# adaLN transformer block with two causal attentions and a top-2 expert layer

A Trainium2 kernel in Tile, and a series of changes to it. Each change is traced through the code, then its result is given.

The figures here are for B = 2 batches of S = 2048 rows, so `NB` is 16 blocks and `NC` is 4 chunks. The kernel keeps `x_sb` in SBUF and runs three phases, each with its own pools: `phase_a` and `phase_b` are causal attentions, and `phase_c` is a softmax router with nine gated experts. In each attention a unit first finds row maxima (`maxima`) and then forms exponentials and weighted sums (`attend`); `interleave` emits the `attend` of one unit alongside the `maxima` of the next. TensorE does products and transposes into PSUM, ScalarE the table functions, VectorE reductions and evacuation, and GpSimd the modulation and residual products in SBUF. The tile framework orders all of this from the reads and writes of each tile, and a tile's slot is handed on only after every instruction that uses the tile.

## The inputs

The reference program's inputs, by name, type and shape:

~~~text
L0_attn_x: float32 [2, 2048, 256]
L0_attn_W: float32 [768, 256]
L0_attn_b: float32 [768]
L0_ffn_w_ln1: float32 [256]
L0_ffn_Wq: float32 [256, 1024]
L0_ffn_Wkva: float32 [256, 64]
L0_ffn_Wkvb: float32 [32, 512]
L0_ffn_Wo: float32 [1024, 256]
L0_ffn_w_ln2: float32 [256]
L0_ffn_Wgate: float32 [256, 8]
L0_ffn_expert_bias: float32 [8]
L0_ffn_Wg: float32 [8, 256, 128]
L0_ffn_Wu: float32 [8, 256, 128]
L0_ffn_Wd: float32 [8, 128, 256]
L0_ffn_sWg: float32 [1, 256, 128]
L0_ffn_sWu: float32 [1, 256, 128]
L0_ffn_sWd: float32 [1, 128, 256]
L0_c: float32 [2, 256]
L0_wmod: float32 [256, 1536]
~~~

## The kernel

This version passes the check below.

~~~python
from contextlib import ExitStack
import concourse.bass as bass
import concourse.tile as tile
from concourse import mybir
from concourse._compat import with_exitstack
from concourse.masks import make_identity
F32 = mybir.dt.float32
BF16 = mybir.dt.bfloat16
AF = mybir.ActivationFunctionType
ALU = mybir.AluOpType
AX = mybir.AxisListType
PSUM = bass.MemoryType.PSUM
P = 128
C = 256
KT = C // P
CH = 512
EPS = 1e-5
NEG = -1e30
H1, D1 = 16, 16
H2, NOPE, ROPE = 16, 32, 32
E = 8
NE = E + 1
def interleave(first, second):
    alive = [g for g in (first, second) if g is not None]
    while alive:
        for g in list(alive):
            try:
                next(g)
            except StopIteration:
                alive.remove(g)
@with_exitstack
def adaln_block(
    ctx: ExitStack,
    tc: tile.TileContext,
    x_in: bass.AP,
    c_t: bass.AP,
    wmod: bass.AP,
    wq1: bass.AP,
    wk1: bass.AP,
    wv1: bass.AP,
    bqk: bass.AP,
    bv1: bass.AP,
    w_ln1: bass.AP,
    wq2: bass.AP,
    wkva: bass.AP,
    wkvb: bass.AP,
    wo: bass.AP,
    w_ln2: bass.AP,
    wgate: bass.AP,
    ebias: bass.AP,
    wg: bass.AP,
    wu: bass.AP,
    wd: bass.AP,
    rope_tab: bass.AP,
    rope_perm: bass.AP,
    out: bass.AP,
):
    nc = tc.nc
    B, S, _ = x_in.shape
    NB = S // P
    NC = S // CH
    const = ctx.enter_context(tc.tile_pool(name="const", bufs=1))
    xpool = ctx.enter_context(tc.tile_pool(name="xpool", bufs=1))
    ps_sc = ctx.enter_context(tc.tile_pool(name="ps_sc", bufs=3, space=PSUM))
    ps_o = ctx.enter_context(tc.tile_pool(name="ps_o", bufs=1, space=PSUM))
    ps_mm = ctx.enter_context(tc.tile_pool(name="ps_mm", bufs=1, space=PSUM))
    def sc_tile(name):
        return ps_sc.tile([P, 2, CH], F32, tag="sc", name=name)
    def o_tile(name):
        return ps_o.tile([P, CH], F32, tag="o", name=name)
    def mm_tile(name):
        return ps_mm.tile([P, CH], F32, tag="mm", name=name)
    x_sb = []
    for b in range(B):
        xb = xpool.tile([P, NB, C], F32, tag=f"x{b}", name=f"x_sb{b}")
        for ch in range(NC):
            nc.sync.dma_start(
                out=xb[:, 4 * ch : 4 * ch + 4, :],
                in_=x_in[b, ch * CH : (ch + 1) * CH, :].rearrange("(n p) c -> p n c", p=P),
            )
        x_sb.append(xb)
    ident = const.tile([P, P], F32, name="ident")
    make_identity(nc, ident)
    identb = const.tile([P, P], BF16, name="identb")
    nc.vector.tensor_copy(identb, ident)
    maskb = const.tile([P, P], BF16, name="maskb")
    nc.gpsimd.memset(maskb, 0.0)
    nc.gpsimd.affine_select(
        out=maskb,
        in_=maskb,
        compare_op=ALU.is_ge,
        fill=NEG,
        base=0,
        pattern=[[-1, P]],
        channel_multiplier=1,
    )
    mod_b = const.tile([P, B, 3, C], F32, name="mod_b")
    def modulation(mod_a):
        with tc.tile_pool(name="modw", bufs=1) as mp:
            wmod_sb = mp.tile([P, KT, 6 * C], F32, name="wmod_sb")
            nc.scalar.dma_start(out=wmod_sb, in_=wmod.rearrange("(t p) n -> p t n", p=P))
            ct = mp.tile([P, KT, B], F32, name="ct")
            nc.scalar.dma_start(out=ct, in_=c_t.rearrange("(t p) b -> p t b", p=P))
            sct = mp.tile([P, KT, B], F32, name="sct")
            nc.scalar.activation(sct, ct, AF.Silu)
            scb = mp.tile([P, KT, B, P], F32, name="scb")
            nc.vector.tensor_copy(scb, sct.unsqueeze(3).to_broadcast([P, KT, B, P]))
            for b in range(B):
                for n in range(3):
                    ps = mm_tile(f"mod_ps{b}_{n}")
                    for t in range(KT):
                        nc.tensor.matmul(
                            ps,
                            lhsT=scb[:, t, b, :],
                            rhs=wmod_sb[:, t, n * CH : (n + 1) * CH],
                            start=(t == 0),
                            stop=(t == KT - 1),
                        )
                    for i in range(2):
                        m = 2 * n + i
                        dst = (mod_a if m < 3 else mod_b)[:, b, m % 3, :]
                        src = ps[:, i * C : (i + 1) * C]
                        if m % 3 == 1:
                            nc.vector.tensor_scalar_add(dst, src, 1.0)
                        else:
                            nc.vector.tensor_copy(dst, src)
                for md in (mod_a, mod_b):
                    gate = md[:, b, 2, :]
                    sgn = mp.tile([P, C], F32, tag="sgn", name=f"sgn{b}")
                    mag = mp.tile([P, C], F32, tag="mag", name=f"mag{b}")
                    nc.vector.tensor_scalar(sgn, gate, 0.0, 2.0, ALU.is_ge, ALU.mult)
                    nc.vector.tensor_scalar_add(sgn, sgn, -1.0)
                    nc.vector.scalar_tensor_tensor(mag, gate, -1.0, gate, ALU.mult, ALU.max)
                    nc.vector.tensor_scalar_max(mag, mag, 0.25)
                    nc.vector.tensor_mul(gate, sgn, mag)
    def stats(pool, src, what, rms=False):
        bn = pool.tile([P, NB, 6], F32, tag="bn", name=f"bn_{what}")
        mv = pool.tile([P, NB, 2], F32, tag="mv", name=f"mv_{what}")
        for n in range(NB):
            nc.vector.bn_stats(bn[:, n, :], src[:, n, :])
            nc.vector.bn_aggr(mv[:, n, :], bn[:, n, :])
        r = pool.tile([P, NB], F32, tag="rstd", name=f"r_{what}")
        v = pool.tile([P, NB], F32, tag="var", name=f"v_{what}")
        t = pool.tile([P, NB], F32, tag="newton", name=f"t_{what}")
        if rms:
            nc.vector.tensor_mul(v, mv[:, :, 0], mv[:, :, 0])
            nc.vector.tensor_add(v, v, mv[:, :, 1])
            nc.vector.tensor_scalar_add(v, v, EPS)
        else:
            nc.vector.tensor_scalar_add(v, mv[:, :, 1], EPS)
        nc.scalar.activation(r, v, AF.Sqrt)
        nc.vector.reciprocal(r, r)
        nc.vector.tensor_mul(t, r, r)
        nc.vector.tensor_mul(t, t, v)
        nc.vector.tensor_scalar(t, t, -0.5, 1.5, ALU.mult, ALU.add)
        nc.vector.tensor_mul(r, r, t)
        return mv, r
    def rows(ap, n):
        return ap.unsqueeze(1).to_broadcast([P, n, ap.shape[1]])
    def modulated(dst, src, mv, r, md, b, ch):
        for i in range(4):
            n = 4 * ch + i
            nc.vector.tensor_scalar(
                dst[:, i, :], src[:, n, :], mv[:, n, 0:1], r[:, n : n + 1], ALU.subtract, ALU.mult
            )
        nc.gpsimd.tensor_mul(dst, dst, rows(md[:, b, 1, :], 4))
        nc.gpsimd.tensor_add(dst, dst, rows(md[:, b, 0, :], 4))
    def transposed(src, what):
        ps = sc_tile(f"tr_{what}")
        for t in range(KT):
            for i in range(4):
                nc.tensor.transpose(
                    ps[:, t, i * P : (i + 1) * P], src[:, i, t * P : (t + 1) * P], ident
                )
        return ps
    def normalised(src, pool, what):
        x, r, ch = src
        xn = pool.tile([P, 4, C], F32, tag="xn", name=f"xn_{what}")
        for i in range(4):
            n = 4 * ch + i
            nc.scalar.activation(xn[:, i, :], x[:, n, :], AF.Copy, scale=r[:, n : n + 1])
        return transposed(xn, what)
    def phase_a():
        with ExitStack() as es:
            wp = es.enter_context(tc.tile_pool(name="a_w", bufs=1))
            mod_a = wp.tile([P, B, 3, C], F32, name="mod_a")
            modulation(mod_a)
            wq_sb = wp.tile([P, KT, 4 * P], F32, name="wq_sb")
            wk_sb = wp.tile([P, KT, 4 * P], F32, name="wk_sb")
            wv_sb = wp.tile([P, KT, C], F32, name="wv_sb")
            bqk_sb = wp.tile([P, 8], F32, name="bqk_sb")
            bv_sb = wp.tile([P, C], F32, name="bv_sb")
            nc.scalar.dma_start(out=wq_sb, in_=wq1.rearrange("(t p) n -> p t n", p=P))
            nc.scalar.dma_start(out=wk_sb, in_=wk1.rearrange("(t p) n -> p t n", p=P))
            nc.scalar.dma_start(out=wv_sb, in_=wv1.rearrange("(t p) n -> p t n", p=P))
            nc.scalar.dma_start(out=bqk_sb, in_=bqk)
            nc.scalar.dma_start(out=bv_sb, in_=bv1.partition_broadcast(P))
            n_mt = 2
            mts = []
            for i in range(n_mt):
                mt = wp.tile([P, 4, P], F32, name=f"mt{i}")
                nc.vector.memset(mt, 0.0)
                mts.append(mt)
            big = es.enter_context(tc.tile_pool(name="a_big", bufs=1))
            work = es.enter_context(tc.tile_pool(name="a_work", bufs=2))
            small = es.enter_context(tc.tile_pool(name="a_small", bufs=4))
            ppool = es.enter_context(tc.tile_pool(name="a_p", bufs=4))
            def prologue(b):
                xb = x_sb[b]
                mv, r = stats(work, xb, f"a{b}")
                hT = big.tile([P, KT, S], F32, tag="hT", name=f"hT{b}")
                for ch in range(NC):
                    hn = work.tile([P, 4, C], F32, tag="hn", name=f"hn{b}_{ch}")
                    modulated(hn, xb, mv, r, mod_a, b, ch)
                    ps = transposed(hn, f"a{b}_{ch}")
                    nc.scalar.copy(hT[:, :, ch * CH : (ch + 1) * CH], ps)
                    gh = work.tile([P, 4, C], F32, tag="gh", bufs=1, name=f"gh{b}_{ch}")
                    nc.gpsimd.tensor_mul(gh, hn, rows(mod_a[:, b, 2, :], 4))
                    xs = xb[:, 4 * ch : 4 * ch + 4, :]
                    nc.gpsimd.tensor_add(xs, xs, gh)
                v1 = big.tile([P, NB, 8, 3, D1], F32, tag="v1", name=f"v1_{b}")
                nc.gpsimd.memset(v1[:, :, :, 1, :], 1.0)
                for ch in range(NC):
                    ps = sc_tile(f"v_ps{b}_{ch}")
                    for i in range(4):
                        n = 4 * ch + i
                        for t in range(KT):
                            nc.tensor.matmul(
                                ps[:, i // 2, (i % 2) * C : (i % 2 + 1) * C],
                                lhsT=hT[:, t, n * P : (n + 1) * P],
                                rhs=wv_sb[:, t, :],
                                start=(t == 0),
                                stop=(t == KT - 1),
                            )
                    for i in range(4):
                        nc.vector.tensor_add(
                            v1[:, 4 * ch + i, :, 0::2, :],
                            ps[:, i // 2, (i % 2) * C : (i % 2 + 1) * C].rearrange(
                                "p (m h d) -> p m h d", h=2, d=D1
                            ),
                            bv_sb.rearrange("p (m h d) -> p m h d", h=2, d=D1),
                        )
                qk = []
                for g in range(4):
                    pair = []
                    for s, (w, nm) in enumerate(((wq_sb, "q"), (wk_sb, "k"))):
                        t_sb = big.tile([P, S], F32, tag=f"{nm}T", bufs=4, name=f"{nm}T{b}_{g}")
                        for c2 in range(0, NC, 2):
                            ps = sc_tile(f"{nm}_ps{b}_{g}_{c2}")
                            m = min(2, NC - c2)
                            for i in range(m):
                                cs = slice((c2 + i) * CH, (c2 + i + 1) * CH)
                                for t in range(KT):
                                    nc.tensor.matmul(
                                        ps[:, i, :],
                                        lhsT=w[:, t, g * P : (g + 1) * P],
                                        rhs=hT[:, t, cs],
                                        start=(t == 0),
                                        stop=(t == KT - 1),
                                    )
                            dst = t_sb[:, c2 * CH : (c2 + m) * CH]
                            src = ps[:, 0:m, :].rearrange("p a n -> p (a n)")
                            bias = bqk_sb[:, 4 * s + g : 4 * s + g + 1]
                            if s == 0:
                                nc.vector.tensor_scalar_add(dst, src, bias)
                            else:
                                nc.scalar.activation(dst, src, AF.Identity, bias=bias)
                        pair.append(t_sb)
                    qk.append(pair)
                return v1, qk
            def maxima(u, unit, q1a):
                b, g, qc, (v1, qk) = unit
                qT, kT = qk[g]
                mt = mts[u % n_mt]
                for qi in range(4):
                    qb = 4 * qc + qi
                    mp = small.tile([P, 4, NC], F32, tag="mpart", name=f"mp{u}_{qi}")
                    for kc in range(qc + 1):
                        diag = kc == qc
                        w = (qi + 1) * P if diag else CH
                        for hp in range(2):
                            ps = sc_tile(f"s1_{u}_{qi}_{kc}_{hp}")
                            for j in range(2):
                                r0 = 32 * (2 * hp + j)
                                nc.tensor.matmul(
                                    ps[:, j, 0:w],
                                    lhsT=qT[r0 : r0 + 32, qb * P : (qb + 1) * P],
                                    rhs=kT[r0 : r0 + 32, kc * CH : kc * CH + w],
                                    start=True,
                                    stop=not diag,
                                )
                            if diag:
                                for j in range(2):
                                    nc.tensor.matmul(
                                        ps[:, j, w - P : w],
                                        lhsT=identb,
                                        rhs=maskb,
                                        start=False,
                                        stop=True,
                                    )
                            nc.vector.tensor_reduce(
                                mp[:, 2 * hp : 2 * hp + 2, kc], ps[:, :, 0:w], AX.X, ALU.max
                            )
                            yield
                    nc.vector.tensor_reduce(
                        mt[:, qi, 16::32], mp[:, :, 0 : qc + 1], AX.X, ALU.max, negate=True
                    )
                ps = mm_tile(f"mt_ps{u}")
                for qi in range(4):
                    nc.tensor.transpose(ps[:, qi * P : (qi + 1) * P], mt[:, qi, :], ident)
                nc.vector.tensor_add(q1a, ps, qT[:, qc * CH : (qc + 1) * CH])
            def attend(u, unit, q1a):
                b, g, qc, (v1, qk) = unit
                kT = qk[g][1]
                vf = v1.rearrange("p n m s d -> p n (m s d)")
                o = o_tile(f"o{u}")
                nkb = 4 * (qc + 1)
                late = []
                def weigh():
                    kb, hp, off, pt = late.pop(0)
                    for j in range(2):
                        hh = 2 * hp + j
                        c0 = (2 * g + hp) * 3 * D1 + j * D1
                        nc.tensor.matmul(
                            o[32 * hh : 32 * hh + 32, off:CH],
                            lhsT=vf[:, kb, c0 : c0 + 2 * D1],
                            rhs=pt[:, j, 0 : CH - off],
                            start=(kb == 0),
                            stop=(kb == nkb - 1),
                        )
                for kb in range(nkb):
                    off = max(0, kb - 4 * qc) * P
                    w = CH - off
                    for hp in range(2):
                        ps = sc_tile(f"s2_{u}_{kb}_{hp}")
                        diag = kb >= 4 * qc
                        for j in range(2):
                            r0 = 32 * (2 * hp + j)
                            nc.tensor.matmul(
                                ps[:, j, 0:w],
                                lhsT=kT[r0 : r0 + 32, kb * P : (kb + 1) * P],
                                rhs=q1a[r0 : r0 + 32, off:CH],
                                start=True,
                                stop=not diag,
                            )
                        if diag:
                            for j in range(2):
                                nc.tensor.matmul(
                                    ps[:, j, 0:P], lhsT=maskb, rhs=identb, start=False, stop=True
                                )
                        pt = ppool.tile([P, 2, CH], F32, tag="p", name=f"p{u}_{kb}_{hp}")
                        nc.scalar.activation(pt[:, :, 0:w], ps[:, :, 0:w], AF.Exp)
                        late.append((kb, hp, off, pt))
                        if len(late) > 2:
                            weigh()
                        yield
                while late:
                    weigh()
                osb = work.tile([P, CH], F32, tag="osb", name=f"osb{u}")
                nc.vector.tensor_copy(osb, o)
                ps = mm_tile(f"ot{u}")
                for qi in range(4):
                    nc.tensor.transpose(
                        ps[:, qi * P : (qi + 1) * P], osb[:, qi * P : (qi + 1) * P], ident
                    )
                p4 = ps.rearrange("p (m s d) -> p m s d", s=4, d=D1)
                rs = small.tile([P, 8, 2, 1], F32, tag="rs", name=f"rs{u}")
                nc.vector.reciprocal(rs, p4[:, :, 1:3, 0:1])
                at = work.tile([P, 8, 2, D1], F32, tag="at", name=f"at{u}")
                nc.vector.tensor_mul(at, p4[:, :, 0::3, :], rs.to_broadcast([P, 8, 2, D1]))
                cs = slice(64 * g, 64 * g + 64)
                at3 = at.rearrange("p (n m) h d -> p n (m h d)", n=4)
                nc.gpsimd.tensor_mul(at3, at3, rows(mod_a[:, b, 2, cs], 4))
                xs = x_sb[b][:, 4 * qc : 4 * qc + 4, cs]
                nc.gpsimd.tensor_add(xs, xs, at3)
            pending, u = None, 0
            for b in range(B):
                made = prologue(b)
                for g in range(4):
                    for qc in range(NC):
                        unit = (b, g, qc, made)
                        q1a = work.tile([P, CH], F32, tag="q1a", name=f"q1a{u}")
                        interleave(pending, maxima(u, unit, q1a))
                        pending = attend(u, unit, q1a)
                        u += 1
                interleave(pending, None)
                pending = None
    def phase_b(x2s):
        with ExitStack() as es:
            wp = es.enter_context(tc.tile_pool(name="b_w", bufs=1))
            wq_sb = wp.tile([P, KT, 8 * P], F32, name="wq2_sb")
            wa_sb = wp.tile([P, KT, 64], F32, name="wkva_sb")
            wb_sb = wp.tile([32, H2 * NOPE], F32, name="wkvb_sb")
            wo_sb = wp.tile([P, 4, C], F32, name="wo_sb")
            w1_sb = wp.tile([P, KT], F32, name="w_ln1_sb")
            tab = wp.tile([P, S], F32, name="rope_tab_sb")
            perm = wp.tile([P, 64], F32, name="rope_perm_sb")
            nc.sync.dma_start(out=wa_sb, in_=wkva.rearrange("(t p) n -> p t n", p=P))
            nc.sync.dma_start(out=w1_sb, in_=w_ln1.rearrange("(t p) -> p t", p=P))
            nc.sync.dma_start(out=tab, in_=rope_tab)
            nc.sync.dma_start(out=perm, in_=rope_perm)
            nc.sync.dma_start(out=wb_sb, in_=wkvb)
            nc.sync.dma_start(out=wq_sb, in_=wq2.rearrange("(t p) n -> p t n", p=P))
            nc.sync.dma_start(out=wo_sb, in_=wo.rearrange("(g p) n -> p g n", p=P))
            kps = []
            for i in range(2):
                kp = wp.tile([97, S], F32, name=f"kp{i}")
                nc.vector.memset(kp[96:97, :], 1.0)
                kps.append(kp)
            n_q = 2
            qps = []
            for i in range(n_q):
                qp = wp.tile([97, 2, CH], F32, name=f"qp{i}")
                nc.vector.memset(qp[32:64, 0, :], 0.0)
                nc.vector.memset(qp[0:32, 1, :], 0.0)
                qps.append(qp)
            v2s = []
            for i in range(2):
                v2 = wp.tile([P, NB, 2, 3, NOPE], F32, name=f"v2_{i}")
                nc.gpsimd.memset(v2[:, :, :, 1, :], 1.0)
                v2s.append(v2)
            big = es.enter_context(tc.tile_pool(name="b_big", bufs=1))
            work = es.enter_context(tc.tile_pool(name="b_work", bufs=2))
            one = es.enter_context(tc.tile_pool(name="b_one", bufs=1))
            small = es.enter_context(tc.tile_pool(name="b_small", bufs=4))
            ppool = es.enter_context(tc.tile_pool(name="b_p", bufs=3))
            def prologue(b):
                xb, x2 = x_sb[b], x2s[b]
                mv, r = stats(one, xb, f"b{b}")
                for ch in range(NC):
                    modulated(x2[:, 4 * ch : 4 * ch + 4, :], xb, mv, r, mod_b, b, ch)
                _, r = stats(one, x2, f"r{b}", rms=True)
                xnT = big.tile([P, KT, S], F32, tag="xnT", name=f"xnT{b}")
                lat = big.tile([32, S], F32, tag="lat", name=f"lat{b}")
                for ch in range(NC):
                    cs = slice(ch * CH, (ch + 1) * CH)
                    ps = normalised((x2, r, ch), one, f"b{b}_{ch}")
                    for t in range(KT):
                        nc.vector.tensor_scalar_mul(xnT[:, t, cs], ps[:, t, :], w1_sb[:, t : t + 1])
                    ps = sc_tile(f"lat_ps{b}_{ch}")
                    for t in range(KT):
                        for r0, c0 in ((0, 0), (64, 32)):
                            nc.tensor.matmul(
                                ps[r0 : r0 + 32, 0, :],
                                lhsT=wa_sb[:, t, c0 : c0 + 32],
                                rhs=xnT[:, t, cs],
                                start=(t == 0),
                                stop=(t == KT - 1),
                            )
                    nc.scalar.copy(lat[:, cs], ps[0:32, 0, :])
                    rot = work.tile([P, CH], F32, tag="rot", name=f"krot{b}_{ch}")
                    nc.scalar.copy(rot[64:96, :], ps[64:96, 0, :])
                    nc.tensor.matmul(
                        ps[0:32, 1, :], lhsT=perm[64:96, 0:32], rhs=rot[64:96, :], start=True, stop=True
                    )
                    t2 = work.tile([P, CH], F32, tag="t2", name=f"kt2_{b}_{ch}")
                    nc.vector.tensor_mul(t2[64:96, :], ps[0:32, 1, :], tab[0:32, cs])
                    nc.gpsimd.tensor_mul(rot[64:96, :], rot[64:96, :], tab[64:96, cs])
                    for kp in kps:
                        nc.gpsimd.tensor_add(kp[64:96, cs], rot[64:96, :], t2[64:96, :])
                return xnT, lat
            def values(g, lat, v2):
                for n8 in range(0, NB, 8):
                    ps = sc_tile(f"v2_ps{g}_{n8}")
                    m = min(8, NB - n8)
                    for i in range(m):
                        n = n8 + i
                        nc.tensor.matmul(
                            ps[:, i // 4, (i % 4) * P : (i % 4 + 1) * P],
                            lhsT=lat[:, n * P : (n + 1) * P],
                            rhs=wb_sb[:, g * P : (g + 1) * P],
                            start=True,
                            stop=True,
                        )
                    nc.scalar.copy(
                        v2.rearrange("p n m s d -> p (n m) s d")[:, 2 * n8 : 2 * (n8 + m), 0::2, :],
                        ps.rearrange("p a (n s d) -> p (a n) s d", s=2, d=NOPE)[:, 0 : 2 * m, :, :],
                    )
            def keys(pr, lat, kp):
                for c2 in range(0, NC, 2):
                    ps = sc_tile(f"k2_ps{pr}_{c2}")
                    m = min(2, NC - c2)
                    for i in range(m):
                        cs = slice((c2 + i) * CH, (c2 + i + 1) * CH)
                        nc.tensor.matmul(
                            ps[0:64, i, :],
                            lhsT=wb_sb[:, pr * 64 : pr * 64 + 64],
                            rhs=lat[:, cs],
                            start=True,
                            stop=True,
                        )
                    nc.vector.tensor_copy(
                        kp[0:64, c2 * CH : (c2 + m) * CH],
                        ps[0:64, 0:m, :].rearrange("p a n -> p (a n)"),
                    )
            def queries(u, pr, qc, xnT, qp):
                cs = slice(qc * CH, (qc + 1) * CH)
                ps = sc_tile(f"q2_ps{u}")
                for t in range(KT):
                    nc.tensor.matmul(
                        ps[:, 0, :],
                        lhsT=wq_sb[:, t, pr * P : (pr + 1) * P],
                        rhs=xnT[:, t, cs],
                        start=(t == 0),
                        stop=(t == KT - 1),
                    )
                rot = work.tile([P, CH], F32, tag="rot", name=f"qrot{u}")
                nc.scalar.copy(rot[64:128, :], ps[64:128, 0, :])
                nc.vector.tensor_copy(qp[0:32, 0, :], ps[0:32, 0, :])
                nc.vector.tensor_copy(qp[32:64, 1, :], ps[32:64, 0, :])
                nc.tensor.matmul(
                    ps[0:64, 1, :], lhsT=perm[64:128, :], rhs=rot[64:128, :], start=True, stop=True
                )
                t2 = work.tile([P, CH], F32, tag="t2", name=f"qt2_{u}")
                nc.vector.tensor_mul(t2[64:128, :], ps[0:64, 1, :], tab[0:64, cs])
                nc.gpsimd.tensor_mul(rot[64:128, :], rot[64:128, :], tab[64:128, cs])
                nc.gpsimd.tensor_add(qp[64:96, 0, :], rot[64:96, :], t2[64:96, :])
                nc.vector.tensor_add(qp[64:96, 1, :], rot[96:128, :], t2[96:128, :])
            def maxima(u, unit):
                b, pr, qc, xnT, lat, v2, kp, y = unit
                qp = qps[u % n_q]
                if qc == 0:
                    if pr % 2 == 0:
                        values(pr // 2, lat, v2)
                    keys(pr, lat, kp)
                queries(u, pr, qc, xnT, qp)
                yield
                mx = small.tile([P, 4, 2], F32, tag="mx", name=f"mx{u}")
                for qi in range(4):
                    mp = small.tile([P, 2, NC], F32, tag="mpart", name=f"mpb{u}_{qi}")
                    for kc in range(qc + 1):
                        diag = kc == qc
                        w = (qi + 1) * P if diag else CH
                        ps = sc_tile(f"t1_{u}_{qi}_{kc}")
                        for j in range(2):
                            nc.tensor.matmul(
                                ps[:, j, 0:w],
                                lhsT=qp[0:96, j, qi * P : (qi + 1) * P],
                                rhs=kp[0:96, kc * CH : kc * CH + w],
                                start=True,
                                stop=not diag,
                            )
                        if diag:
                            for j in range(2):
                                nc.tensor.matmul(
                                    ps[:, j, w - P : w],
                                    lhsT=identb,
                                    rhs=maskb,
                                    start=False,
                                    stop=True,
                                )
                        nc.vector.tensor_reduce(mp[:, :, kc], ps[:, :, 0:w], AX.X, ALU.max)
                        yield
                    nc.vector.tensor_reduce(
                        mx[:, qi, :], mp[:, :, 0 : qc + 1], AX.X, ALU.max, negate=True
                    )
                for j in range(2):
                    ps = mm_tile(f"mx_ps{u}_{j}")
                    for qi in range(4):
                        nc.tensor.matmul(
                            ps[96:97, qi * P : (qi + 1) * P],
                            lhsT=mx[:, qi, j : j + 1],
                            rhs=ident,
                            start=True,
                            stop=True,
                        )
                    nc.vector.tensor_copy(qp[96:97, j, :], ps[96:97, :])
            def attend(u, unit):
                b, pr, qc, xnT, lat, v2, kp, y = unit
                qp = qps[u % n_q]
                g, pp = pr // 2, pr % 2
                vf = v2.rearrange("p n m s d -> p n (m s d)")
                o = o_tile(f"ob{u}")
                nkb = 4 * (qc + 1)
                late = []
                def weigh():
                    kb, off, pt = late.pop(0)
                    for j in range(2):
                        c0 = (3 * pp + j) * NOPE
                        nc.tensor.matmul(
                            o[64 * j : 64 * j + 64, off:CH],
                            lhsT=vf[:, kb, c0 : c0 + 2 * NOPE],
                            rhs=pt[:, j, 0 : CH - off],
                            start=(kb == 0),
                            stop=(kb == nkb - 1),
                        )
                for kb in range(nkb):
                    off = max(0, kb - 4 * qc) * P
                    w = CH - off
                    diag = kb >= 4 * qc
                    ps = sc_tile(f"t2_{u}_{kb}")
                    for j in range(2):
                        nc.tensor.matmul(
                            ps[:, j, 0:w],
                            lhsT=kp[:, kb * P : (kb + 1) * P],
                            rhs=qp[:, j, off:CH],
                            start=True,
                            stop=not diag,
                        )
                    if diag:
                        for j in range(2):
                            nc.tensor.matmul(
                                ps[:, j, 0:P], lhsT=maskb, rhs=identb, start=False, stop=True
                            )
                    pt = ppool.tile([P, 2, CH], F32, tag="p", name=f"pb{u}_{kb}")
                    nc.scalar.activation(
                        pt[:, :, 0:w], ps[:, :, 0:w], AF.Exp, scale=(NOPE + ROPE) ** -0.5
                    )
                    late.append((kb, off, pt))
                    if len(late) > 1:
                        weigh()
                    yield
                while late:
                    weigh()
                osb = work.tile([P, CH], F32, tag="osb", name=f"osbb{u}")
                nc.vector.tensor_copy(osb, o)
                ps = mm_tile(f"obt{u}")
                for qi in range(4):
                    nc.tensor.transpose(
                        ps[:, qi * P : (qi + 1) * P], osb[:, qi * P : (qi + 1) * P], ident
                    )
                p4 = ps.rearrange("p (n s d) -> p n s d", s=4, d=NOPE)
                rs = small.tile([P, 4, 2, 1], F32, tag="rs", name=f"rsb{u}")
                nc.vector.reciprocal(rs, p4[:, :, 1:3, 0:1])
                nc.vector.tensor_mul(
                    y[:, 4 * qc : 4 * qc + 4, 64 * pp : 64 * pp + 64].rearrange(
                        "p n (h d) -> p n h d", d=NOPE
                    ),
                    p4[:, :, 0::3, :],
                    rs.to_broadcast([P, 4, 2, NOPE]),
                )
                if pp == 1:
                    ps = mm_tile(f"yt{u}")
                    for qi in range(4):
                        nc.tensor.transpose(ps[:, qi * P : (qi + 1) * P], y[:, 4 * qc + qi, :], ident)
                    yT = work.tile([P, CH], F32, tag="yT", name=f"yT{u}")
                    nc.vector.tensor_copy(yT, ps)
                    ps = sc_tile(f"wo_ps{u}")
                    for qi in range(4):
                        nc.tensor.matmul(
                            ps[:, qi // 2, (qi % 2) * C : (qi % 2 + 1) * C],
                            lhsT=yT[:, qi * P : (qi + 1) * P],
                            rhs=wo_sb[:, g, :],
                            start=True,
                            stop=True,
                        )
                    xs = x2s[b][:, 4 * qc : 4 * qc + 4, :]
                    nc.vector.tensor_add(xs, ps.rearrange("p a (n c) -> p (a n) c", c=C), xs)
            pending, u = None, 0
            for b in range(B):
                xnT, lat = prologue(b)
                for pr in range(H2 // 2):
                    if pr % 2 == 0:
                        y = big.tile([P, NB, P], F32, tag="y", name=f"y{b}_{pr}")
                    for qc in range(NC):
                        unit = (b, pr, qc, xnT, lat, v2s[(pr // 2) % 2], kps[pr % 2], y)
                        interleave(pending, maxima(u, unit))
                        pending = attend(u, unit)
                        u += 1
                interleave(pending, None)
                pending = None
    def phase_c(x2s):
        with ExitStack() as es:
            wp = es.enter_context(tc.tile_pool(name="c_w", bufs=1))
            w2_sb = wp.tile([P, KT], F32, name="w_ln2_sb")
            wgate_sb = wp.tile([P, KT, E], F32, name="wgate_sb")
            eb_sb = wp.tile([P, E], F32, name="eb_sb")
            nc.scalar.dma_start(out=w2_sb, in_=w_ln2.rearrange("(t p) -> p t", p=P))
            nc.scalar.dma_start(out=wgate_sb, in_=wgate.rearrange("(t p) e -> p t e", p=P))
            nc.scalar.dma_start(out=eb_sb, in_=ebias.partition_broadcast(P))
            wg_sb = wp.tile([P, NE, KT, P], F32, name="wg_sb")
            wu_sb = wp.tile([P, NE, KT, P], F32, name="wu_sb")
            wd_sb = wp.tile([P, NE, C], F32, name="wd_sb")
            for e0 in range(0, NE, 3):
                es_ = slice(e0, e0 + 3)
                for dst, src in ((wg_sb, wg), (wu_sb, wu)):
                    for t in range(KT):
                        nc.sync.dma_start(
                            out=dst[:, es_, t, :],
                            in_=src[es_, t * P : (t + 1) * P, :].rearrange("e p i -> p e i"),
                        )
                nc.sync.dma_start(out=wd_sb[:, es_, :], in_=wd[es_].rearrange("e i c -> i e c"))
            sel = wp.tile([E, E, P], F32, name="sel")
            nc.vector.tensor_copy(sel, ident[0:E, 0:E].unsqueeze(2).to_broadcast([E, E, P]))
            rank = wp.tile([P, E], F32, name="rank")
            for e in range(E):
                nc.vector.memset(rank[:, e : e + 1], float(E - e))
            big = es.enter_context(tc.tile_pool(name="c_big", bufs=2))
            work = es.enter_context(tc.tile_pool(name="c_work", bufs=2))
            gate = es.enter_context(tc.tile_pool(name="c_gate", bufs=1))
            def each(ap):
                return ap.unsqueeze(2).to_broadcast([P, NB, E])
            def routing(b):
                x2 = x2s[b]
                _, r = stats(gate, x2, f"c{b}", rms=True)
                xnT = big.tile([P, KT, S], F32, tag="xnT", name=f"x2nT{b}")
                for ch in range(NC):
                    ps = normalised((x2, r, ch), gate, f"c{b}_{ch}")
                    for t in range(KT):
                        nc.vector.tensor_scalar_mul(
                            xnT[:, t, ch * CH : (ch + 1) * CH], ps[:, t, :], w2_sb[:, t : t + 1]
                        )
                def g3(nm):
                    return gate.tile([P, NB, E], F32, tag=nm, name=f"{nm}{b}")
                def g2(nm):
                    return gate.tile([P, NB], F32, tag=nm, name=f"{nm}{b}")
                ps = o_tile(f"lg{b}")
                for n in range(NB):
                    for t in range(KT):
                        nc.tensor.matmul(
                            ps[:, n * E : (n + 1) * E],
                            lhsT=xnT[:, t, n * P : (n + 1) * P],
                            rhs=wgate_sb[:, t, :],
                            start=(t == 0),
                            stop=(t == KT - 1),
                        )
                p = g3("p")
                top, tot = g2("top"), g2("tot")
                nc.vector.tensor_add(
                    p, ps[:, 0 : NB * E].rearrange("p (n e) -> p n e", e=E), rows(eb_sb, NB)
                )
                nc.vector.tensor_reduce(top, p, AX.X, ALU.max)
                nc.vector.tensor_sub(p, p, each(top))
                nc.scalar.activation(p, p, AF.Exp)
                nc.vector.tensor_reduce(tot, p, AX.X, ALU.add)
                nc.vector.reciprocal(tot, tot)
                nc.vector.tensor_mul(p, p, each(tot))
                left, first, second, tmp = g3("left"), g3("first"), g3("second"), g3("tmp")
                m1, m2, best = g2("m1"), g2("m2"), g2("best")
                def pick(hot, src, m):
                    nc.vector.tensor_reduce(m, src, AX.X, ALU.max)
                    nc.vector.tensor_tensor(tmp, src, each(m), ALU.is_equal)
                    nc.vector.tensor_mul(tmp, tmp, rows(rank, NB))
                    nc.vector.tensor_reduce(best, tmp, AX.X, ALU.max)
                    nc.vector.tensor_tensor(hot, tmp, each(best), ALU.is_equal)
                pick(first, p, m1)
                nc.vector.scalar_tensor_tensor(left, first, -2.0, p, ALU.mult, ALU.add)
                pick(second, left, m2)
                nc.vector.tensor_add(first, first, second)
                nc.vector.tensor_mul(p, p, first)
                nc.vector.tensor_add(m1, m1, m2)
                nc.vector.reciprocal(m1, m1)
                nc.vector.tensor_mul(p, p, each(m1))
                cT = big.tile([E, S], F32, tag="cT", name=f"cT{b}")
                for ch in range(NC):
                    ps = mm_tile(f"ct_ps{b}_{ch}")
                    for i in range(4):
                        nc.tensor.transpose(ps[0:E, i * P : (i + 1) * P], p[:, 4 * ch + i, :], ident)
                    nc.vector.tensor_copy(cT[:, ch * CH : (ch + 1) * CH], ps[0:E, :])
                return xnT, cT
            def experts(b, ch, xnT, cT):
                cs = slice(ch * CH, (ch + 1) * CH)
                act = big.tile([P, NE, CH], F32, tag="act", name=f"act{b}_{ch}")
                for e in range(NE):
                    ps = sc_tile(f"gu{b}_{ch}_{e}")
                    for i, w in enumerate((wg_sb, wu_sb)):
                        for t in range(KT):
                            nc.tensor.matmul(
                                ps[:, i, :],
                                lhsT=w[:, e, t, :],
                                rhs=xnT[:, t, cs],
                                start=(t == 0),
                                stop=(t == KT - 1),
                            )
                    sg = work.tile([P, CH], F32, tag="sg", name=f"sg{b}_{ch}_{e}")
                    nc.scalar.activation(sg, ps[:, 0, :], AF.Silu)
                    nc.vector.tensor_mul(act[:, e, :], ps[:, 1, :], sg)
                    if e < E:
                        spread = o_tile(f"cb{b}_{ch}_{e}")
                        nc.tensor.matmul(
                            spread, lhsT=sel[:, e, :], rhs=cT[:, cs], start=True, stop=True
                        )
                        nc.vector.tensor_mul(act[:, e, :], spread, act[:, e, :])
                return act
            def combine(b, ch, act):
                res = work.tile([P, 4, C], F32, tag="res", name=f"res{b}_{ch}")
                ns = slice(4 * ch, 4 * ch + 4)
                for half in range(2):
                    ps = mm_tile(f"dn{b}_{ch}_{half}")
                    for i in range(2):
                        ts = slice((2 * half + i) * P, (2 * half + i + 1) * P)
                        for e in range(NE):
                            nc.tensor.matmul(
                                ps[:, i * C : (i + 1) * C],
                                lhsT=act[:, e, ts],
                                rhs=wd_sb[:, e, :],
                                start=(e == 0),
                                stop=(e == NE - 1),
                            )
                    n0 = 4 * ch + 2 * half
                    nc.vector.tensor_add(
                        res[:, 2 * half : 2 * half + 2, :],
                        ps.rearrange("p (n c) -> p n c", c=C),
                        x2s[b][:, n0 : n0 + 2, :],
                    )
                nc.gpsimd.tensor_mul(res, res, rows(mod_b[:, b, 2, :], 4))
                nc.gpsimd.tensor_add(res, res, x_sb[b][:, ns, :])
                nc.sync.dma_start(
                    out=out[b, ch * CH : (ch + 1) * CH, :].rearrange("(n p) c -> p n c", p=P),
                    in_=res,
                )
            pending = None
            for b in range(B):
                xnT, cT = routing(b)
                for ch in range(NC):
                    act = experts(b, ch, xnT, cT)
                    if pending is not None:
                        combine(*pending)
                    pending = (b, ch, act)
            combine(*pending)
    phase_a()
    x2pool = ctx.enter_context(tc.tile_pool(name="x2pool", bufs=1))
    x2s = [x2pool.tile([P, NB, C], F32, tag=f"x2_{b}", name=f"x2_sb{b}") for b in range(B)]
    phase_b(x2s)
    phase_c(x2s)
def _layout(np, inp):
    f = lambda n: np.ascontiguousarray(inp[n])
    x = f("L0_attn_x")
    s = x.shape[1]
    w, bias = f("L0_attn_W"), f("L0_attn_b")
    def padded(part):
        o = np.zeros((C, H1, 32), w.dtype)
        o[:, :, :D1] = part.T.reshape(C, H1, D1)
        return o.reshape(C, H1 * 32)
    def padded_bias(part, seventeenth):
        o = np.zeros((H1, 32), w.dtype)
        o[:, :D1] = part.reshape(H1, D1)
        o[:, D1] = seventeenth
        return o.reshape(4, P).T
    wq2 = f("L0_ffn_Wq").reshape(C, H2 // 2, 2, 2, 32).transpose(0, 1, 3, 2, 4).reshape(C, H2 * 64)
    wo = f("L0_ffn_Wo").reshape(H2, NOPE + ROPE, C)[:, :NOPE].reshape(H2 * NOPE, C)
    d = ROPE
    freqs = np.float32(1.0) / np.float32(100000.0) ** (np.arange(0, d, 2, dtype=np.float32) / np.float32(d))
    ang = np.outer(np.arange(s, dtype=np.float32), freqs).astype(np.float32)
    cos, sin = (np.repeat(t.T, 2, axis=0).astype(np.float32) for t in (np.cos(ang), np.sin(ang)))
    tab = np.concatenate([sin, sin, cos, cos], axis=0)
    perm = np.zeros((P, 64), np.float32)
    for h in range(2):
        for i in range(0, 32, 2):
            perm[64 + 32 * h + i + 1, 32 * h + i] = -1.0
            perm[64 + 32 * h + i, 32 * h + i + 1] = 1.0
    arrays = {
        "x": x,
        "c_t": f("L0_c").T,
        "wmod": f("L0_wmod"),
        "wq1": padded(w[0:C]),
        "wk1": padded(w[C : 2 * C]),
        "wv1": w[2 * C :].T,
        "bqk": np.concatenate([padded_bias(bias[0:C], 0.0), padded_bias(bias[C : 2 * C], 1.0)], axis=1),
        "bv1": bias[2 * C :],
        "w_ln1": f("L0_ffn_w_ln1"),
        "wq2": wq2,
        "wkva": f("L0_ffn_Wkva"),
        "wkvb": f("L0_ffn_Wkvb"),
        "wo": wo,
        "w_ln2": f("L0_ffn_w_ln2"),
        "wgate": f("L0_ffn_Wgate"),
        "ebias": f("L0_ffn_expert_bias"),
        "wg": np.concatenate([f("L0_ffn_Wg"), f("L0_ffn_sWg")], axis=0),
        "wu": np.concatenate([f("L0_ffn_Wu"), f("L0_ffn_sWu")], axis=0),
        "wd": np.concatenate([f("L0_ffn_Wd"), f("L0_ffn_sWd")], axis=0),
        "rope_tab": tab,
        "rope_perm": perm,
    }
    return {k: np.ascontiguousarray(v) for k, v in arrays.items()}
def _program(laid, shape):
    import concourse.bacc as _bacc
    nc = _bacc.Bacc("TRN2", target_bir_lowering=False, num_devices=1)
    arrays, args = {}, []
    for name, a in laid.items():
        arrays[f"in_{name}_dram"] = a
        args.append(
            nc.dram_tensor(f"in_{name}_dram", a.shape, mybir.dt.from_np(a.dtype), kind="ExternalInput").ap()
        )
    args.append(nc.dram_tensor("out_0_dram", shape, F32, kind="ExternalOutput").ap())
    with tile.TileContext(nc) as tc:
        adaln_block(tc, *args)
    return nc, arrays
def kernel(**inputs):
    import numpy as _np
    from concourse.bass_utils import run_bass_kernel_spmd as _run
    inputs = {k: _np.asarray(v) for k, v in inputs.items()}
    laid = _layout(_np, inputs)
    nc, arrays = _program(laid, laid["x"].shape)
    r = _run(nc, [arrays], core_ids=[0])
    return r.results[0]["out_0_dram"]
~~~

## The check

Each version is built for the chip and then run in the instruction-level simulator with its race detector on. The run must end, and the outputs must be finite and agree with the reference within bounds. A version can fail by a data race (a PSUM bank conflict among them), a semaphore race, a deadlock, NaN or inf, wrong values, a read of memory that it has not written, or a refusal by the build. The simulator fills memory that was never written with NaN and refuses most reads of bytes that still belong to an earlier tile. Tile gives a tile its slot at its first write; tiles of one tag take their slots in the order in which the code first writes them, while other ready work may be reordered; a deadlock over slots is found when the kernel is built.

## Change 1, to the kernel above

This one passes the check and is taken as given; some later changes start from it.

~~~diff
--- before.py
+++ after.py
@@ -140,20 +140,14 @@
             nc.vector.bn_stats(bn[:, n, :], src[:, n, :])
             nc.vector.bn_aggr(mv[:, n, :], bn[:, n, :])
         r = pool.tile([P, NB], F32, tag="rstd", name=f"r_{what}")
-        v = pool.tile([P, NB], F32, tag="var", name=f"v_{what}")
-        t = pool.tile([P, NB], F32, tag="newton", name=f"t_{what}")
         if rms:
-            nc.vector.tensor_mul(v, mv[:, :, 0], mv[:, :, 0])
-            nc.vector.tensor_add(v, v, mv[:, :, 1])
-            nc.vector.tensor_scalar_add(v, v, EPS)
+            nc.vector.tensor_mul(r, mv[:, :, 0], mv[:, :, 0])
+            nc.vector.tensor_add(r, r, mv[:, :, 1])
+            nc.vector.tensor_scalar_add(r, r, EPS)
         else:
-            nc.vector.tensor_scalar_add(v, mv[:, :, 1], EPS)
-        nc.scalar.activation(r, v, AF.Sqrt)
+            nc.vector.tensor_scalar_add(r, mv[:, :, 1], EPS)
+        nc.scalar.activation(r, r, AF.Sqrt)
         nc.vector.reciprocal(r, r)
-        nc.vector.tensor_mul(t, r, r)
-        nc.vector.tensor_mul(t, t, v)
-        nc.vector.tensor_scalar(t, t, -0.5, 1.5, ALU.mult, ALU.add)
-        nc.vector.tensor_mul(r, r, t)
         return mv, r
     def rows(ap, n):
         return ap.unsqueeze(1).to_broadcast([P, n, ap.shape[1]])
@@ -214,7 +208,7 @@
                     modulated(hn, xb, mv, r, mod_a, b, ch)
                     ps = transposed(hn, f"a{b}_{ch}")
                     nc.scalar.copy(hT[:, :, ch * CH : (ch + 1) * CH], ps)
-                    gh = work.tile([P, 4, C], F32, tag="gh", bufs=1, name=f"gh{b}_{ch}")
+                    gh = work.tile([P, 4, C], F32, tag="gh", name=f"gh{b}_{ch}")
                     nc.gpsimd.tensor_mul(gh, hn, rows(mod_a[:, b, 2, :], 4))
                     xs = xb[:, 4 * ch : 4 * ch + 4, :]
                     nc.gpsimd.tensor_add(xs, xs, gh)
~~~

## Change 2, on top of change 1

~~~diff
--- before.py
+++ after.py
@@ -208,7 +208,7 @@
                     modulated(hn, xb, mv, r, mod_a, b, ch)
                     ps = transposed(hn, f"a{b}_{ch}")
                     nc.scalar.copy(hT[:, :, ch * CH : (ch + 1) * CH], ps)
-                    gh = work.tile([P, 4, C], F32, tag="gh", name=f"gh{b}_{ch}")
+                    gh = work.tile([P, 4, C], F32, tag="gh", bufs=1, name=f"gh{b}_{ch}")
                     nc.gpsimd.tensor_mul(gh, hn, rows(mod_a[:, b, 2, :], 4))
                     xs = xb[:, 4 * ch : 4 * ch + 4, :]
                     nc.gpsimd.tensor_add(xs, xs, gh)
@@ -377,8 +377,7 @@
                         interleave(pending, maxima(u, unit, q1a))
                         pending = attend(u, unit, q1a)
                         u += 1
-                interleave(pending, None)
-                pending = None
+            interleave(pending, None)
     def phase_b(x2s):
         with ExitStack() as es:
             wp = es.enter_context(tc.tile_pool(name="b_w", bufs=1))
~~~

The change returns `gh` to one slot and, in `phase_a`, runs the last `attend` of a batch alongside the next batch's first `maxima`, draining only after the final batch. Two things are to be checked: whether each `gh` write can wait for the previous `tensor_add(xs, xs, gh)`, and whether the next `prologue` can get slots for `v1` and `kT` while the pending `attend` has yet to read the old ones.

Each `gh` is written by `nc.gpsimd.tensor_mul(gh, hn, ...)` and last read by the `nc.gpsimd.tensor_add(xs, xs, gh)` of the same trip. That add needs only `gh` and a chunk of `xb` whose other readers in `prologue` come earlier, so the next `gh` write can always go ahead.

Batch 0 has sixteen units. When `prologue(1)` is traced, `pending` is the `attend` of unit 15, which has emitted nothing. Tag `v1` has one slot, and its tile is still to be read by that unit's `weigh` through `vf`, so batch 1's `nc.gpsimd.memset(v1[:, :, :, 1, :], 1.0)` waits. The `v_ps` tiles of chunks 0, 1 and 2 take all three `sc` slots. Each is read by the `nc.vector.tensor_add` into the new `v1`, which has no slot, so the `v_ps` of chunk 3 waits.

Unit 15's `s2_` tiles follow that `v_ps` in tag `sc`. Without them there is no `pt`, no `weigh` and no release of the old `v1`: the circle closes. Batch 1's `kT` writes need `k_ps` tiles from later in the same tag and are never reached.

Verdict: it deadlocks.

Result: the version deadlocked.

~~~text
DeadlockException: Deadlock detected!
Tile v1_1_4831 (needed by I-4832, InstMemset from kernel.py::216) is waiting for a slot of tag 'v1' of pool 'a_big' (bufs=1); all of that tag's slots are held by v1_0_312.
Tile v_ps1_3_4872 (needed by I-4873, InstMatmult from kernel.py::222) is waiting for a slot of tag 'sc' of pool 'ps_sc' (bufs=3); all of that tag's slots are held by v_ps1_0_4833, v_ps1_1_4846, v_ps1_2_4859.
If the tiles on a line above must be live at the same time, raise bufs= for their tag or give some of them another tag.
  line 877, in kernel: nc, arrays = _program(laid, laid["x"].shape)
  line 869, in _program: with tile.TileContext(nc) as tc:
~~~

## Change 3, on top of change 1

~~~diff
--- before.py
+++ after.py
@@ -686,7 +686,7 @@
                 return ap.unsqueeze(2).to_broadcast([P, NB, E])
             def routing(b):
                 x2 = x2s[b]
-                _, r = stats(gate, x2, f"c{b}", rms=True)
+                _, r = stats(work, x2, f"c{b}", rms=True)
                 xnT = big.tile([P, KT, S], F32, tag="xnT", name=f"x2nT{b}")
                 for ch in range(NC):
                     ps = normalised((x2, r, ch), gate, f"c{b}_{ch}")
~~~

The change makes `routing` in `phase_c` take the `stats` tiles `bn`, `mv` and `r` from `work`, with two slots per tag, in place of `gate`, with one. Two things are to be checked: whether the pools open in `phase_c` still fit SBUF with the added slots, and whether `r` keeps its slot until the last `normalised` call of its batch has read it.

Per partition, `xpool` takes 32 KiB, `const` 7 and `x2pool` 32. In `c_w`, `wg_sb`, `wu_sb` and `wd_sb` take 9 each, `sel` 4 and the rest under 0.2. `c_big` has two slots each of `xnT` (16), `cT` (8) and `act` (18), which is 84. `c_work` has two slots of `sg` (2) and `res` (4), which is 12, and now two of `bn` (384 B), `mv` (128 B) and `r` (64 B), which is 1.125. `c_gate` keeps `xn` (4) and the ten routing tiles (2.8). The sum is under 206.2 KiB. The Trainium skill, page "SBUF — State Buffer", leaves 208 of 224 KiB after the descriptor scratch, so all pools fit.

`routing` runs once per batch, so tag `rstd` gets two tiles in this pool and has two slots. Batch 1's `r` needs no slot of batch 0. The sixteen `nc.scalar.activation` reads of `r`, four in each `normalised` call, are accessors of its tile and precede its release. Of `work`, `experts` and `combine` use only tags `sg` and `res`, so they take no slot from it.

Verdict: it passes the check.

Result: the version passed the check.

## Change 4, on top of change 3

~~~diff
--- before.py
+++ after.py
@@ -689,7 +689,7 @@
                 _, r = stats(work, x2, f"c{b}", rms=True)
                 xnT = big.tile([P, KT, S], F32, tag="xnT", name=f"x2nT{b}")
                 for ch in range(NC):
-                    ps = normalised((x2, r, ch), gate, f"c{b}_{ch}")
+                    ps = normalised((x2, r, ch), work, f"c{b}_{ch}")
                     for t in range(KT):
                         nc.vector.tensor_scalar_mul(
                             xnT[:, t, ch * CH : (ch + 1) * CH], ps[:, t, :], w2_sb[:, t : t + 1]
~~~

The change makes `normalised` in `routing` take its `xn` tile from `work`, with two slots, in place of `gate`, with one. Two things are to be checked: whether each `xn` keeps its slot until the transposes in `transposed` have read it, and whether the pools open in `phase_c` still fit SBUF with two `xn` slots in `work`.

Each `normalised` call writes one `xn` with four `nc.scalar.activation` instructions, and `transposed` reads it with eight `nc.tensor.transpose` instructions. With two slots, chunk 2 takes the slot of chunk 0 and waits for those eight reads. They wait for the writes of `xn` and for an `sc` slot, which the reads of tiles earlier in that tag free. The slot order holds.

Per partition, `xpool` takes 32 KiB, `const` 7 and `x2pool` 32, together 71. `c_w` holds `wg_sb`, `wu_sb` and `wd_sb` at 9 each and `sel` at 4, so at least 31. `c_big` has two slots of `xnT` (16), `cT` (8) and `act` (18), which is 84. `c_work` has two slots of `sg` (2), `res` (4), `xn` (4) and the `stats` tiles (576 B), which is 21.1.

That is 207.1 KiB before the last pool, `c_gate`. It still needs five `[P, NB, E]` tiles of 512 B and five `[P, NB]` tiles of 64 B, 2.8 KiB in all. The sum is 209.9, above the 208 KiB that the Trainium skill, page "SBUF — State Buffer", leaves. `c_gate` has no room.

Verdict: the build refuses it.

Result: the version was refused by the build.

~~~text
ValueError: Not enough space for pool "c_gate" with 2.8125 kb per partition, max_allocated=0 in MemoryType.SB. There was 0.5625 kb per partition left
  Pool allocated at kernel.py:684
  line 878, in kernel: nc, arrays = _program(laid, laid["x"].shape)
  line 871, in _program: adaln_block(tc, *args)
~~~
